# A change to a kernel

A Trainium2 kernel in Tile for eight cores. Each change is traced through the code before it is run; then its result is given, and at the end why.

## The inputs

From the reference program:

~~~python
kernel_name = 'mk_cond_seq_d1_seqx_r2_45b632'
~~~

The reference program's inputs, by name, type and shape, before any split over the cores:

~~~text
x: bfloat16 [2, 2048, 512]
cond_1024: bfloat16 [2, 512]
L0_cond_Wqkv: bfloat16 [512, 1536]
L0_cond_Wproj: bfloat16 [512, 512]
L0_cond_bproj: bfloat16 [512]
L0_cond_W1: bfloat16 [512, 2048]
L0_cond_b1: bfloat16 [2048]
L0_cond_W2: bfloat16 [2048, 512]
L0_cond_b2: bfloat16 [512]
L0_cond_g1: bfloat16 [512]
L0_cond_be1: bfloat16 [512]
L0_cond_g2: bfloat16 [512]
L0_cond_be2: bfloat16 [512]
L0_cond_Wada: bfloat16 [512, 3072]
L0_cond_bada: bfloat16 [3072]
~~~

## The kernel

This version passes the check below.

~~~python
from contextlib import ExitStack
import concourse.bass as bass
from concourse import mybir
from concourse.kernels.custom_comms.operand import DstId, remote_transfer
from concourse.libnrt import TRN2_NUM_CORES_PER_NODE, PhysicalAddress, get_dma_mask_from_physical, logical_to_physical_core_id
BF = mybir.dt.bfloat16
F32 = mybir.dt.float32
I32 = mybir.dt.int32
ALU = mybir.AluOpType
ACTF = mybir.ActivationFunctionType
ENG = mybir.EngineType
GROUPS = [list(range(8))]
D = 512
T = 2048
SCALE = 32.0 ** -0.5
NP = 6
ROW_SUM = (1e-26, 1e30)
def input_shard_spec():
    return {"x": (None, None, None)}
def gather_plan(node_parity):
    phys = [logical_to_physical_core_id(lg, node_parity, trn_type="TRN2") for lg in range(TRN2_NUM_CORES_PER_NODE)]
    plan = {}
    for lg, ph in enumerate(phys):
        root = phys[lg - lg % 8]
        plan[ph] = (lg % 8, root, get_dma_mask_from_physical(ph, root))
    arrivals = {}
    for rank, root, mask in plan.values():
        arrivals[root] = arrivals.get(root, 0) + bin(mask).count("1")
    return plan, arrivals
LAT = 0.2
class Model:
    def __init__(self, **start):
        self.t = start
        self.bank_free = [0.0, 0.0]
        self.bank_open = [False, False]
        self.tasks = []
    def op(self, eng, dur, ready=0.0):
        self.t[eng] = max(self.t[eng], ready) + dur
        return self.t[eng] + LAT
    def pe(self, n, cols, ready=0.0):
        return self.op("PE", n * (cols / 2073 + 0.016), ready)
    def bank(self, n=2):
        free = [f for f, o in zip(self.bank_free[:n], self.bank_open) if not o]
        return min(free) if free else None
    def take(self, n=2):
        i = min((f, -i, i) for i, (f, o) in enumerate(zip(self.bank_free[:n], self.bank_open)) if not o)[2]
        self.bank_open[i] = True
        return i
    def give(self, i, at):
        self.bank_open[i] = False
        self.bank_free[i] = at
    def add(self, rank, gen):
        task = [rank, gen, next(gen, None)]
        if task[2]:
            self.tasks.append(task)
            self.tasks.sort(key=lambda e: e[0])
    def advance(self, task):
        task[2] = next(task[1], None)
        if task[2] is None:
            self.tasks.remove(task)
    def has_work(self):
        for task in self.tasks:
            r = task[2][0]()
            if task[0] >= 10 and task[2][1] and r is not None and r <= self.t["PE"] + 0.5:
                return True
        return False
    def run(self, warm_up, hurry, until=lambda: False):
        while self.tasks and not until():
            now = self.t["PE"]
            pick, later, near = None, None, None
            limit = hurry()
            for task in self.tasks:
                ready, cost, eng = task[2]
                r = ready()
                if r is None:
                    continue
                if cost == 0:
                    if r <= now + 0.1 and (eng is None or self.t[eng] <= now + 0.3):
                        pick = task
                        break
                elif r <= now + 0.05:
                    if task[0] < 10 or limit is None or now + cost <= limit:
                        pick = task
                        break
                    near = near or task
                    continue
                if later is None or r < later[0]:
                    later = (r, task)
            if pick is None:
                if later is None and near is None:
                    raise RuntimeError("the schedule is stuck")
                if later is None:
                    pick = near
                else:
                    idle = min(later[0] - now - 0.1, 0.6)
                    if idle > 0.35:
                        warm_up(int(idle / 0.27))
                        self.t["PE"] = now + 0.27 * int(idle / 0.27)
                        continue
                    pick = later[1]
            self.advance(pick)
def kernel(tc, ins, outs):
    nc = tc.nc
    x, cond = ins["x"], ins["cond_1024"]
    Wqkv, Wproj, bproj = ins["L0_cond_Wqkv"], ins["L0_cond_Wproj"], ins["L0_cond_bproj"]
    W1, b1, W2, b2 = ins["L0_cond_W1"], ins["L0_cond_b1"], ins["L0_cond_W2"], ins["L0_cond_b2"]
    g1, be1, g2, be2 = ins["L0_cond_g1"], ins["L0_cond_be1"], ins["L0_cond_g2"], ins["L0_cond_be2"]
    Wada, bada = ins["L0_cond_Wada"], ins["L0_cond_bada"]
    out = outs[0]
    pid = nc.partition_id()
    bsel = nc.snap(nc.s_assert_within(pid >> 2, 0, 1))
    hg = nc.snap(nc.s_assert_within(pid & 3, 0, 3))
    with ExitStack() as es:
        cst = es.enter_context(tc.sbuf_pool(name="cst", bufs=1))
        wk = es.enter_context(tc.sbuf_pool(name="wk", bufs=2))
        ppool = es.enter_context(tc.sbuf_pool(name="pp", bufs=NP))
        ps_av = es.enter_context(tc.psum_pool(name="ps_av", bufs=1))
        ps_g = es.enter_context(tc.psum_pool(name="ps_g", bufs=1))
        M = Model(PE=22.5, ACT=22.0, DVE=23.5, POOL=23.5)
        n_g = [0]
        def g_tile(shape, dtype, name, i=None):
            if i is None:
                n_g[0] += 1
                i = n_g[0] % 2
            if i > 1:
                t = spare[i // 2 - 1][:, i % 2, :]
                return t if len(shape) == 2 else t.rearrange("p (a b) -> p a b", a=shape[1])
            return ps_g.tile(shape, dtype, name=name, tag=f"g{i}")
        spare = []
        rows = cst.tile([24, 128], BF, name="rows")
        r4 = lambda ap: ap.rearrange("(k c) -> k c", c=128)
        xb = cst.tile([128, 16, D], BF, name="xb")
        xv = x.rearrange("b (n p) f -> b p n f", p=128)[bass.ds(bsel, 1)].rearrange("b p n f -> (b p) n f")
        wada = cst.tile([128, 4, 1024], BF, name="wada", tag="early")
        wadb = cst.tile([128, 4, 2048], BF, name="wadb", tag="big")
        wadav = Wada.rearrange("(k p) n -> p k n", p=128)
        wq = cst.tile([128, 4, 3, 128], BF, name="wq")
        wqv = Wqkv.rearrange("(k p) (j h c) -> p k j h c", p=128, j=3, c=128)
        nc.sync.dma_start(out=xb[:, 0:4, :], in_=xv[:, 0:4, :])
        nc.sync.dma_start(out=wada[:, :, 0:512], in_=wadav[:, :, 0:512])
        nc.scalar.dma_start(out=rows[0:8, :], in_=cond.rearrange("b (k c) -> (b k) c", c=128))
        nc.scalar.dma_start(out=rows[8:16, :], in_=r4(bada[0:1024]))
        nc.scalar.dma_start(out=rows[16:20, :], in_=r4(g1))
        nc.scalar.dma_start(out=rows[20:24, :], in_=r4(be1))
        nc.scalar.preload_act_table_set("natural_log_exp_and_others")
        nc.sync.dma_start(out=wada[:, :, 512:1024], in_=wadav[:, :, 512:1024])
        for j in (1, 0, 2):
            nc.sync.dma_start(out=wq[:, :, j, :], in_=wqv[:, :, j, bass.ds(hg, 1), :].rearrange("p k h c -> p k (h c)"))
        nc.sync.dma_start(out=xb[:, 4:8, :], in_=xv[:, 4:8, :])
        for c in range(2, 4):
            nc.sync.dma_start(out=xb[:, 4 * c:4 * c + 4, :], in_=xv[:, 4 * c:4 * c + 4, :])
        nc.sync.dma_start(out=wadb[:], in_=wadav[:, :, 1024:3072])
        b1r = cst.tile([16, 128], BF, name="b1r")
        nc.sync.dma_start(out=b1r[:], in_=r4(b1))
        vecs = cst.tile([128, 8, D], BF, name="vecs")
        nc.sync.dma_start(out=vecs[:, 0:4, :], in_=bada[1024:3072].rearrange("(o n f) -> o n f", o=1, f=D).broadcast_to([128, 4, D]))
        for i, v in enumerate((bproj, b2, g2, be2)):
            nc.sync.dma_start(out=vecs[:, 4 + i, :], in_=v.rearrange("(o f) -> o f", o=1).broadcast_to([128, D]))
        xr = cst.tile([128, 4, D], BF, name="xr")
        for b in range(2):
            src = x[b].rearrange("(q s a) f -> s a q f", q=4, s=8)[bass.ds(pid, 1)].rearrange("s a q f -> (s a) q f")
            nc.sync.dma_start(out=xr[64 * b:64 * b + 64], in_=src)
        wp = cst.tile([128, 4, D], BF, name="wp")
        nc.sync.dma_start(out=wp[:], in_=Wproj.rearrange("(k p) n -> p k n", p=128))
        w1 = cst.tile([128, 4, 2048], BF, name="w1")
        w2 = cst.tile([128, 16, D], BF, name="w2")
        ident = cst.tile([128, 128], BF, name="ident")
        nc.gpsimd.memset(ident[:], 0.0)
        nc.gpsimd.affine_select(out=ident[:], in_=ident[:], pattern=[[-1, 128]], compare_op=ALU.not_equal, fill=1.0, base=0, channel_multiplier=1)
        cap = cst.tile([128, 4, 128], BF, name="cap")
        nc.gpsimd.memset(cap[:], 3e38)
        nc.gpsimd.affine_select(out=cap[:], in_=cap[:], pattern=[[0, 4], [1, 128]], compare_op=ALU.is_ge, fill=0.0, base=0, channel_multiplier=-1)
        vv = cst.tile([128, 16, 4, 33], BF, name="vv")
        nc.gpsimd.memset(vv[:, :, :, 32:33], 1.0)
        epsc = cst.tile([128, 1], F32, name="epsc")
        nc.vector.memset(epsc[:], 1e-5)
        ones = cst.tile([128, 1], BF, name="ones")
        nc.vector.memset(ones[:], 1.0)
        mhalf = cst.tile([128, 4], F32, name="mhalf")
        nc.gpsimd.memset(mhalf[:], -0.5)
        zero = cst.tile([128, 512], BF, name="zero")
        nc.vector.memset(zero[:], 0.0)
        es.enter_context(tc.manual_schedule(engines={ENG.PE, ENG.Activation, ENG.DVE, ENG.Pool, ENG.SP}))
        def warm_up(n):
            free = M.bank()
            if free is None:
                return
            i = M.take()
            M.give(i, free)
            warm = g_tile([128, 512], F32, "warm", i)
            for _ in range(n):
                nc.tensor.matmul(warm[:], lhsT=zero[:, 0:128], rhs=zero[:], start=True, stop=True)
        def ln_stats(src, st):
            for i, t in enumerate(src):
                nc.vector.bn_stats(st[0][:, i, :], t)
            for i, t in enumerate(src):
                nc.vector.bn_aggr(st[1][:, i, :], st[0][:, i, :])
        def ln_rstd(st, act=False):
            if act:
                nc.scalar.activation(st[2][:], st[1][:, :, 1], ACTF.Ln, bias=epsc[:])
                nc.scalar.activation(st[2][:], st[2][:], ACTF.Exp, scale=-0.5)
                return
            nc.gpsimd.tensor_scalar(st[2][:], st[1][:, :, 1], 1e-5, None, op0=ALU.add)
            nc.gpsimd.tensor_tensor(st[2][:], st[2][:], mhalf[:, 0:st[2].shape[1]], ALU.pow)
        def ln_shift(st):
            nc.vector.scalar_tensor_tensor(st[3][:], st[1][:, :, 0], -1.0, st[2][:], ALU.mult, ALU.mult)
        def ln_tiles(n):
            return [wk.tile([128, n, 6], F32, name=f"st{n}"), wk.tile([128, n, 2], F32, name=f"mv{n}"),
                    wk.tile([128, n], F32, name=f"rs{n}"), wk.tile([128, n], F32, name=f"nm{n}")]
        def normalise(c, st, tiles):
            for i in tiles:
                nc.vector.tensor_scalar(xb[:, 4 * c + i, :], xb[:, 4 * c + i, :], st[2][:, i:i + 1], st[3][:, i:i + 1], op0=ALU.mult, op1=ALU.add)
        def part(st, lo, hi):
            return [t[:, lo:hi] for t in st]
        qT = cst.tile([128, T], BF, name="qT")
        kT = cst.tile([128, T], BF, name="kT")
        warm_up(4)
        tp = g_tile([128, 24], BF, "tp")
        nc.tensor.transpose(tp[:], rows[:], ident[0:24, 0:24])
        warm_up(9)
        cols = cst.tile([128, 24], F32, name="cols")
        nc.vector.tensor_copy(cols[:], tp[:])
        sgm = cst.tile([128, 8], F32, name="sgm")
        nc.vector.tensor_scalar(sgm[:], cols[:, 0:8], -80.0, None, op0=ALU.max)
        nc.scalar.activation(sgm[:], sgm[:], ACTF.Exp, scale=-1.0)
        nc.vector.tensor_scalar(sgm[:], sgm[:], 1.0, None, op0=ALU.add)
        nc.vector.reciprocal(sgm[:], sgm[:])
        sil = cst.tile([128, 2, 4], BF, name="sil")
        nc.vector.tensor_tensor(sil[:].rearrange("p b k -> p (b k)"), cols[:, 0:8], sgm[:], ALU.mult)
        st0 = ln_tiles(4)
        for lo in (0, 2):
            ln_stats([xb[:, lo + i, :] for i in range(2)], part(st0, lo, lo + 2))
            ln_rstd(part(st0, lo, lo + 2), act=True)
        for lo in (0, 2):
            ln_shift(part(st0, lo, lo + 2))
            normalise(0, st0, (lo,))
            i = lo + 1
            nc.scalar.activation(xb[:, i, :], xb[:, i, :], ACTF.Identity, scale=st0[2][:, i:i + 1], bias=st0[3][:, i:i + 1])
        mps = g_tile([128, 8, 2], F32, "mps")
        for ct in range(8):
            for k in range(4):
                nc.tensor.matmul(mps[:, ct, :], lhsT=wada[:, k, 128 * ct:128 * ct + 128], rhs=sil[:, :, k], start=(k == 0), stop=(k == 3))
        moda = cst.tile([128, 8], F32, name="moda")
        nc.vector.tensor_tensor(moda[:], mps[:, :, bass.ds(bsel, 1)].rearrange("p c o -> p (c o)"), cols[:, 8:16], ALU.add)
        G1 = cst.tile([128, 4], F32, name="G1")
        S1 = cst.tile([128, 4], F32, name="S1")
        nc.vector.scalar_tensor_tensor(G1[:], moda[:, 4:8], 1.0, cols[:, 16:20], ALU.add, ALU.mult)
        nc.vector.scalar_tensor_tensor(S1[:], moda[:, 4:8], 1.0, cols[:, 20:24], ALU.add, ALU.mult)
        nc.vector.tensor_tensor(S1[:], S1[:], moda[:, 0:4], ALU.add)
        xmT0 = wk.tile([128, 4, 512], BF, name="xmT")
        def modulate(c, dst, ct, t_ps):
            if c < 2 and ct % 2:
                nc.scalar.activation(dst, t_ps, ACTF.Identity, scale=G1[:, ct:ct + 1], bias=S1[:, ct:ct + 1])
            else:
                nc.vector.tensor_scalar(dst, t_ps, G1[:, ct:ct + 1], S1[:, ct:ct + 1], op0=ALU.mult, op1=ALU.add)
        with tc.psum_pool(name="ps_t", bufs=1) as ps_t:
            t4 = [ps_t.tile([128, 512], BF, name=f"t4{ct}") for ct in range(4)]
            for i in range(4):
                for ct in range(4):
                    nc.tensor.transpose(t4[ct][:, 128 * i:128 * i + 128], xb[:, i, 128 * ct:128 * ct + 128], ident[:])
            for ct in range(4):
                modulate(0, xmT0[:, ct, :], ct, t4[ct][:])
        ps_s = es.enter_context(tc.psum_pool(name="ps_s", bufs=1))
        pk = g_tile([128, 512], F32, "pk")
        pq = g_tile([128, 512], F32, "pq")
        for k in range(4):
            nc.tensor.matmul(pk[:], lhsT=wq[:, k, 1, :], rhs=xmT0[:, k, :], start=(k == 0), stop=(k == 3))
            nc.tensor.matmul(pq[:], lhsT=wq[:, k, 0, :], rhs=xmT0[:, k, :], start=(k == 0), stop=(k == 3))
        st1 = ln_tiles(4)
        ln_stats([xb[:, 4 + i, :] for i in range(2)], part(st1, 0, 2))
        nc.scalar.activation(kT[:, 0:512], pk[:], ACTF.Copy)
        nc.vector.tensor_copy(qT[:, 0:512], pq[:])
        ln_rstd(part(st1, 0, 2), act=True)
        ln_stats([xb[:, 6 + i, :] for i in range(2)], part(st1, 2, 4))
        ln_shift(part(st1, 0, 2))
        normalise(1, st1, (0, 1))
        at = {}
        def when(*keys):
            def ready():
                return max((at[k] for k in keys), default=0.0) if all(k in at for k in keys) else None
            return ready
        def with_bank(*keys):
            def ready():
                r, f = when(*keys)(), M.bank()
                return None if r is None or f is None else max(r, f)
            return ready
        def any_bank(*keys):
            def ready():
                r, f = when(*keys)(), M.bank(6)
                return None if r is None or f is None else max(r, f)
            return ready
        def now():
            return 0.0
        at["loaded"] = 0.0
        def v_proj(c, xmT):
            yield with_bank(("xm", c)), 0.26, None
            g = M.take()
            p = g_tile([128, 4, 128], F32, "v_ps", g)
            for i in range(4):
                if i:
                    yield now, 0.26, None
                for k in range(4):
                    nc.tensor.matmul(p[:, i, :], lhsT=xmT[:, k, 128 * i:128 * i + 128], rhs=wq[:, k, 2, :], start=(k == 0), stop=(k == 3))
                e = M.pe(4, 128)
            nc.vector.tensor_copy(vv[:, 4 * c:4 * c + 4, :, 0:32], p[:].rearrange("p t (h d) -> p t h d", h=4))
            at["v", c] = M.op("DVE", 0.6, e)
            M.give(g, at["v", c])
        def prep(c, arrival):
            at["x", c] = arrival
            st = ln_tiles(4)
            for lo in (0, 2):
                for i in (lo, lo + 1):
                    yield when(("x", c), ("n", 1) if c == 2 else ("q", 2)), 0, "DVE"
                    nc.vector.bn_stats(st[0][:, i, :], xb[:, 4 * c + i, :])
                    M.op("DVE", 0.6)
                for i in (lo, lo + 1):
                    nc.vector.bn_aggr(st[1][:, i, :], st[0][:, i, :])
                e = M.op("DVE", 0.2)
            ln_rstd(st)
            at["rstd", c] = M.op("POOL", 1.1, e)
            yield when(("rstd", c)), 0, "DVE"
            ln_shift(st)
            e = M.op("DVE", 0.2)
            for i in range(4):
                eng, name, dur = (nc.vector, "DVE", 0.33)
                eng.tensor_scalar(xb[:, 4 * c + i, :], xb[:, 4 * c + i, :], st[2][:, i:i + 1], st[3][:, i:i + 1], op0=ALU.mult, op1=ALU.add)
                e = M.op(name, dur, e)
            at["n", c] = e
        silr = cst.tile([128, 4, 2, 64], BF, name="silr")
        def prep1():
            yield now, 0, None
            ln_rstd(part(st1, 2, 4), act=True)
            e = M.op("ACT", 0.5)
            at["rstd", 1] = e
            yield when(("rstd", 1)), 0, None
            ln_shift(part(st1, 2, 4))
            normalise(1, st1, (2, 3))
            at["n", 1] = M.op("DVE", 0.8, e)
            nc.vector.tensor_copy(silr[:], sil[:].rearrange("p b (k o) -> p k b o", o=1).to_broadcast([128, 4, 2, 64]))
            M.op("DVE", 0.35)
        def evacuate(dst, src, e):
            if M.t["ACT"] < M.t["DVE"]:
                nc.scalar.activation(dst, src, ACTF.Copy)
                return M.op("ACT", 0.5, e)
            nc.vector.tensor_copy(dst, src)
            return M.op("DVE", 0.6, e)
        def qkv(c):
            xmT = None
            for cc in (0, 2):
                yield with_bank(("n", c)), 0.26, None
                if xmT is None:
                    xmT = wk.tile([128, 4, 512], BF, name="xmT")
                g = M.take()
                t_ps = g_tile([128, 2, 512], BF, "t_ps2", g)
                for ct in (cc, cc + 1):
                    if ct > cc:
                        yield now, 0.26, None
                    for i in range(4):
                        nc.tensor.transpose(t_ps[:, ct - cc, 128 * i:128 * i + 128], xb[:, 4 * c + i, 128 * ct:128 * ct + 128], ident[:])
                    e = M.pe(4, 128)
                for ct in (cc, cc + 1):
                    modulate(c, xmT[:, ct, :], ct, t_ps[:, ct - cc, :])
                    e = M.op("ACT" if c < 2 and ct % 2 else "DVE", 0.66 if c < 2 and ct % 2 else 0.46, e)
                M.give(g, e)
            at["xm", c] = e
            for j, dst in ((1, kT), (0, qT)):
                yield with_bank(("xm", c)), 0.26, None
                g = M.take()
                p = g_tile([128, 512], F32, "qk_ps", g)
                for k in range(4):
                    if k:
                        yield now, 0.26, None
                    nc.tensor.matmul(p[:], lhsT=wq[:, k, j, :], rhs=xmT[:, k, :], start=(k == 0), stop=(k == 3))
                    e = M.pe(1, 512)
                e = evacuate(dst[:, 512 * c:512 * c + 512], p[:], e)
                M.give(g, e)
            at["q", c] = e
            yield from v_proj(c, xmT)
        plans = [gather_plan(0), gather_plan(1)]
        n_arms = TRN2_NUM_CORES_PER_NODE if plans[0] == plans[1] else 4 * TRN2_NUM_CORES_PER_NODE
        mod = {}
        def token_mods():
            at["wadb"] = 33.0
            m = []
            for i in range(4):
                yield with_bank("wadb", ("q", 2)), 0.26, None
                g = M.take()
                p = g_tile([128, 512], F32, "m_ps", g)
                for k in range(4):
                    if k:
                        yield now, 0.26, None
                    nc.tensor.matmul(p[:], lhsT=silr[:, k].rearrange("p b o -> p (b o)"), rhs=wadb[:, k, 512 * i:512 * i + 512], start=(k == 0), stop=(k == 3))
                    e = M.pe(1, 512)
                t = cst.tile([128, 512], F32 if i != 1 else BF, name=f"mt{i}")
                nc.vector.tensor_tensor(t[:], p[:], vecs[:, i, :], ALU.add)
                e = M.op("DVE", 0.6, e)
                M.give(g, e)
                m.append(t)
            yield with_bank(), 0.1, None
            g = M.take()
            tb = g_tile([128, 16], BF, "tb", g)
            nc.tensor.transpose(tb[:], b1r[:], ident[0:16, 0:16])
            nc.vector.tensor_copy(b1c[:], tb[:])
            M.give(g, M.op("DVE", 0.1, M.pe(1, 16)))
            gta, shm, scm, gtm = m
            G2 = cst.tile([128, 512], BF, name="G2")
            S2 = cst.tile([128, 512], BF, name="S2")
            gb = cst.tile([128, 512], F32, name="gb")
            gb2 = cst.tile([128, 512], F32, name="gb2")
            xg = cst.tile([128, 4, 512], F32, name="xg", tag="early")
            nc.gpsimd.tensor_tensor(gb[:], gta[:], vecs[:, 4, :], ALU.mult)
            nc.gpsimd.tensor_tensor(xg[:, 0, :], xr[:, 0, :], gb[:], ALU.add)
            at["xg"] = M.op("POOL", 2.3, e)
            yield now, 0, "DVE"
            nc.vector.scalar_tensor_tensor(G2[:], scm[:], 1.0, vecs[:, 6, :], ALU.add, ALU.mult)
            M.op("DVE", 0.6)
            yield now, 0, "DVE"
            nc.vector.scalar_tensor_tensor(S2[:], scm[:], 1.0, vecs[:, 7, :], ALU.add, ALU.mult)
            M.op("DVE", 0.6)
            yield now, 0, "DVE"
            nc.vector.tensor_tensor(S2[:], S2[:], shm[:], ALU.add)
            at["mods"] = max(M.op("DVE", 0.35), at["xg"])
            nc.gpsimd.tensor_tensor(gb2[:], gtm[:], vecs[:, 5, :], ALU.mult)
            for q in range(1, 4):
                nc.gpsimd.tensor_tensor(xg[:, q, :], xr[:, q, :], gb[:], ALU.add)
            M.op("POOL", 4.4)
            mod.update(gta=gta, gtm=gtm, G2=G2, S2=S2, xg=xg, gb2=gb2)
        b1c = cst.tile([128, 16], F32, name="b1c")
        oins, ch = {}, {}
        def proj(qb):
            yield with_bank("mods", ("o", qb), ("xn", qb - 1)), 0.5, None
            oin = oins[qb]
            g = M.take()
            t_ps = g_tile([128, 8, 64], BF, "t_ps", g)
            for r in range(8):
                nc.tensor.transpose(t_ps[:, r, :], oin[:, r, :], ident[0:64, 0:64])
            e = M.pe(8, 128)
            oT = wk.tile([128, 4, 2, 64], BF, name="oT", bufs=3)
            nc.vector.tensor_copy(oT[:], t_ps[:].rearrange("p (b h) a -> p h b a", b=2))
            e = M.op("DVE", 0.4, e)
            M.give(g, e)
            at["oT", qb] = e
            yield any_bank(("oT", qb)), 0.26, None
            g = M.take(6)
            p = g_tile([128, 512], F32, "pr_ps", g)
            for h in range(4):
                if h:
                    yield now, 0.26, None
                nc.tensor.matmul(p[:], lhsT=oT[:, h].rearrange("p b a -> p (b a)"), rhs=wp[:, h, :], start=(h == 0), stop=(h == 3))
                e = M.pe(1, 512)
            x2 = wk.tile([128, 512], F32, name="x2")
            nc.vector.tensor_tensor(x2[:], p[:], mod["gta"][:], ALU.mult)
            e = M.op("DVE", 0.6, e)
            M.give(g, e)
            nc.vector.tensor_tensor(x2[:], x2[:], mod["xg"][:, qb, :], ALU.add)
            st = ln_tiles(1)
            ln_stats([x2[:]], st)
            e = M.op("DVE", 1.5)
            ln_rstd(st)
            x2b = wk.tile([128, 512], F32, name="x2b", bufs=4)
            nc.gpsimd.tensor_tensor(x2b[:], x2[:], mod["gb2"][:], ALU.add)
            at["rs2", qb] = M.op("POOL", 1.0, e)
            M.op("POOL", 1.1)
            yield when(("rs2", qb)), 0, None
            ln_shift(st)
            xn = wk.tile([128, 512], BF, name="xn2", bufs=3)
            nc.vector.tensor_scalar(xn[:], x2[:], st[2][:], st[3][:], op0=ALU.mult, op1=ALU.add)
            nc.vector.tensor_tensor(xn[:], xn[:], mod["G2"][:], ALU.mult)
            nc.vector.tensor_tensor(xn[:], xn[:], mod["S2"][:], ALU.add)
            at["xn", qb] = M.op("DVE", 1.4, at["rs2", qb])
            ch[qb] = dict(xn=xn, x2b=x2b)
            yield with_bank(("xn", qb)), 0.3, None
            g = M.take()
            t_ps = g_tile([128, 4, 128], BF, "t_ps", g)
            for ct in range(4):
                nc.tensor.transpose(t_ps[:, ct, :], xn[:, 128 * ct:128 * ct + 128], ident[:])
            e = M.pe(4, 128)
            xT = wk.tile([128, 4, 128], BF, name="xT", bufs=4)
            nc.vector.tensor_copy(xT[:], t_ps[:])
            at["xT", qb] = M.op("DVE", 0.35, e)
            M.give(g, at["xT", qb])
            ch[qb]["xT"] = xT
        hs = []
        def w1_part(qb, half, g4):
            xT = ch[qb]["xT"]
            g = M.take(6)
            hp = g_tile([128, 4, 128], F32, "h_ps", g)
            for i in range(4):
                if i:
                    yield now, 0.26, None
                ht = 4 * g4 + i
                for k in range(4):
                    nc.tensor.matmul(hp[:, i, :], lhsT=w1[:, k, 128 * ht:128 * ht + 128], rhs=xT[:, k, :], start=(k == 0), stop=(k == 3))
                e = M.pe(4, 128)
            if half is None:
                for i in range(4):
                    ht = 4 * g4 + i
                    nc.scalar.activation(hT[:, 3, ht, :], hp[:, i, :], ACTF.Gelu, bias=b1c[:, ht:ht + 1])
                e = M.op("ACT", 1.0, e)
                at["h", qb, g4] = e
            else:
                bias = b1c[:, 4 * g4:4 * g4 + 4].rearrange("p (g o) -> p g o", o=1).to_broadcast([128, 4, 128])
                nc.vector.tensor_tensor(hs[0][:, half, 4 * g4:4 * g4 + 4, :], hp[:], bias, ALU.add)
                e = M.op("DVE", 0.6, e)
            M.give(g, e)
            return e
        def ffn1(qb, half):
            for g4 in range(4):
                yield any_bank(("xT", qb), "w1"), 0.26, None
                if not hs:
                    hs.append(cst.tile([128, 3, 16, 128], F32, name="hs", tag="big"))
                e = yield from w1_part(qb, half, g4)
            at["hs", qb] = e
        def send(qb, ps):
            n = len(ps)
            w = D // n
            Y = (xb[:, 0:8, :], xb[:, 8:16, :], vecs[:], xb[:, 0:8, :])[qb]
            ov = [out[b].rearrange("(q s a) f -> q a s f", q=4, s=8)[qb] for b in range(2)]
            with tc.collective(replica_groups=GROUPS, shared_outs=[Y], sems=1 + n) as cc:
                entered = cc.remote_sem_update_broadcast(cc.sems[n]).ins
                for i, p in enumerate(ps):
                    c = slice(w * i, w * i + w)
                    y1 = wk.tile([128, 512], F32, name="y1")
                    nc.vector.tensor_tensor(y1[:, c], p[:, 0:w], mod["gtm"][:, c], ALU.mult)
                    y = wk.tile([128, w], BF, name=f"yo{n}", bufs=2 * n)
                    nc.vector.tensor_tensor(y[:], y1[:, c], ch[qb]["x2b"][:, c], ALU.add)
                    for arm in tc.SwitchCoreId([ENG.Pool], n=n_arms):
                        plan, arrivals = plans[arm.node_id_4 & 1]
                        rank, root, mask = plan[arm.pa.phys]
                        to = PhysicalAddress.from_phys(root)
                        cc.remote_dma_fused([remote_transfer(dst_ids=[DstId(rid=to.rid, pnc=to.pnc)], dma_engine_mask=mask,
                                                             remote_sem=cc.sems[i].sem, src=y[:], dst=Y[:, rank, c])])
                        if rank == 0:
                            cc.wait_inc(cc.sems[i], arrivals[root], acquire=[Y[:, :, c]])
                    if i == 0:
                        cc.wait_inc(cc.sems[n], entered.remote_sem_inc(), acquire=[Y])
                    for b in range(2):
                        nc.sync.dma_start(out=ov[b][:, :, c], in_=Y[64 * b:64 * b + 64, :, c])
        hT = cst.tile([128, 4, 16, 128], BF, name="hT")
        def w2_part(p, half, ks, c=slice(0, D)):
            for k in ks:
                nc.tensor.matmul(p, lhsT=hT[:, half, k, :], rhs=w2[:, k, c], start=(k == 0), stop=(k == 15))
                e = M.pe(1, c.stop - c.start)
            return e
        def ffn2(qb, half):
            yield any_bank(("hT", qb), "w2"), 0.26, None
            g = M.take(6)
            p = g_tile([128, 512], F32, "y_ps", g)
            for k in range(16):
                if k:
                    yield now, 0.26, None
                e = w2_part(p[:], half, range(k, k + 1))
            at["y", qb] = e
            send(qb, [p])
            M.give(g, M.op("DVE", 1.2, e))
        halves = [(qb, j, a) for qb in range(4) for j in range(4 * qb + 4) for a in range(2)]
        s_half = [ps_s.tile([128, 2, 512], F32, name=f"s{a}", tag=f"s{a}") for a in range(2)]
        Ps, avs = {}, {}
        def first(n):
            qb, j, a = halves[n]
            return max(0, 128 * (j - 4 * qb))
        def qk_ready(n):
            qb, j, a = halves[n]
            if ("q", qb) not in at or (n >= NP and ("pv", n - NP) not in at):
                return None
            return max(at["q", qb], at["exp", n - 2] if n > 1 else 0.0)
        next_qk = [0]
        def paired(qb, j):
            if (qb, j) not in modes:
                modes[qb, j] = M.has_work() and (qb < 3 or j < 5)
            return modes[qb, j]
        modes = {}
        def qk_gen():
            for n, (qb, j, a) in enumerate(halves):
                q0 = first(n)
                w = 512 - q0
                if n == 14:
                    nc.scalar.dma_start(out=w1[:], in_=W1.rearrange("(k p) n -> p k n", p=128))
                    at["w1"] = M.t["ACT"] + 9.0
                if n == 32:
                    nc.scalar.dma_start(out=w2[:], in_=W2.rearrange("(k p) n -> p k n", p=128))
                    at["w2"] = M.t["ACT"] + 9.0
                both = paired(qb, j)
                if a and both:
                    continue
                last = n + 1 if both else n
                next_qk[0] = last
                yield (lambda: qk_ready(last)), w / 2073 + 0.11, None
                for m in range(n, last + 1):
                    for h in (2 * (m % 2), 2 * (m % 2) + 1):
                        nc.tensor.matmul(s_half[m % 2][:, h % 2, q0:512], lhsT=kT[32 * h:32 * h + 32, 128 * j:128 * j + 128],
                                         rhs=qT[32 * h:32 * h + 32, 512 * qb + q0:512 * qb + 512], start=True, stop=True,
                                         tile_position=(32 * h, 0))
                e = M.op("PE", w / 2073 + 0.11)
                for m in range(n, last + 1):
                    P = ppool.tile([128, 2, 512], BF, name="P")
                    Ps[m] = P
                    nc.scalar.activation(P[:, :, q0:512], s_half[m % 2][:, :, q0:512], ACTF.Exp, scale=SCALE)
                    at["exp", m] = M.op("ACT", 0.06 + w / 600, e)
            next_qk[0] = None
            spare.extend(ps_s.tile([128, 2, 512], F32, name=f"x{a}", tag=f"s{a}") for a in range(2))
            M.bank_free += [at["exp", n - 1]] * 2 + [at["exp", n]] * 2
            M.bank_open += [False] * 4
        def hurry():
            n = next_qk[0]
            r = None if n is None else qk_ready(n)
            return None if r is None else max(r, M.t["ACT"] - 0.6) + 0.15
        def mask_gen():
            for n, (qb, j, a) in enumerate(halves):
                if j < 4 * qb:
                    continue
                yield when(("exp", n)), 0, None
                P, q0 = Ps[n], first(n)
                nc.vector.tensor_tensor(P[:, :, q0:q0 + 128], P[:, :, q0:q0 + 128], cap[:, 0:2], ALU.min)
                at["mask", n] = M.op("DVE", 0.2, at["exp", n])
        def pv_gen():
            at["av", -1] = 0.0
            for n, (qb, j, a) in enumerate(halves):
                d = j - 4 * qb
                m = (4 - max(d, 0)) * 2
                yield when(("mask" if d >= 0 else "exp", n), ("v", j // 4), ("av", qb - 1)), 0.025 * m + 0.1, None
                if j == 0 and a == 0:
                    avs[qb] = [ps_av.tile([128, 2, 4, 33], F32, name=f"av{i}", tag=f"av{i}") for i in range(2)]
                P = Ps.pop(n)
                for i in range(max(d, 0), 4):
                    for h in (2 * a, 2 * a + 1):
                        nc.tensor.matmul(avs[qb][i // 2][:, i % 2, h, :], lhsT=P[:, h - 2 * a, 128 * i:128 * i + 128], rhs=vv[:, j, h, :],
                                         start=(j == 0 and i % 2 == 0 and h == 0), stop=(d == i), skip_group_check=True)
                e = M.op("PE", 0.025 * m + 0.1)
                at["pv", n] = e
                if d == 3 and a == 1:
                    finish_block(qb)
                    at["av", qb] = M.op("DVE", 2.2, e)
                    at["o", qb] = at["av", qb] + 3.0
        inv = cst.tile([128, 4, 4, 4, 1], F32, name="inv")
        def share_guard():
            flat = inv[:].rearrange("p b t h o -> p (b t h o)")
            ok = cst.tile([128, 64], F32, name="ok")
            nc.vector.tensor_scalar(ok[:], flat, 1.0 / ROW_SUM[0], None, op0=ALU.is_le)
            nc.vector.scalar_tensor_tensor(ok[:], flat, 1.0 / ROW_SUM[1], ok[:], ALU.is_ge, ALU.mult)
            cnt = cst.tile([128, 16], BF, name="cnt")
            nc.vector.memset(cnt[:], 0.0)
            with nc.allow_low_precision("counts up to 64"):
                nc.vector.reduce_sum(cnt[:, 0:1], ok[:], axis=mybir.AxisListType.X)
            every = cst.tile([128, 8, 16], BF, name="every")
            with tc.collective(replica_groups=GROUPS, shared_outs=[every[:]], sems=1) as cc:
                inc = cc.remote_dma_broadcast_einops(every[:], cnt[:], remote_sem=cc.sems[0], repeat="R p f -> S p R f")
                cc.wait_inc(cc.sems[0], inc, acquire=[every[:]])
            return every
        def guard_count(every):
            p = g_tile([1, 128], F32, "cnt_ps")
            nc.tensor.matmul(p[:], lhsT=ones[:], rhs=every[:].rearrange("p r f -> p (r f)"), start=True, stop=True)
            tot = cst.tile([1, 1], I32, name="tot")
            with nc.allow_low_precision("a whole number below 2^24"):
                nc.vector.reduce_sum(tot[:], p[:], axis=mybir.AxisListType.X)
            return tot
        def finish_block(qb):
            av = avs.pop(qb)
            o = wk.tile([64, 4, 2, 4, 32], BF, name="o")
            for i in range(2):
                rc = inv[:, qb, 2 * i:2 * i + 2]
                nc.vector.reciprocal(rc, av[i][:, :, :, 32:33])
                for g in range(2):
                    r = slice(64 * g, 64 * g + 64)
                    nc.vector.tensor_tensor(o[:, 2 * i:2 * i + 2, g], av[i][r, :, :, 0:32], rc[r].to_broadcast([64, 2, 4, 32]), ALU.mult)
            exchange(qb, o)
        def exchange(qb, o):
            oin = wk.tile([64, 8, 128], BF, name="oin")
            with tc.collective(replica_groups=GROUPS, shared_outs=[oin[:]], sems=1) as cc:
                inc = cc.remote_dma_broadcast_einops(oin[:], o[:].rearrange("p t i h d -> p (t i) (h d)"), remote_sem=cc.sems[0],
                                                     rearrange="R p S c -> S p R c")
                cc.wait_inc(cc.sems[0], inc, acquire=[oin[:]])
            oins[qb] = oin
        def gelu(half):
            nc.scalar.activation(hT[:, half].rearrange("p b c -> p (b c)"), hs[0][:, half].rearrange("p b c -> p (b c)"), ACTF.Gelu)
            return M.op("ACT", 1.76)
        def gelus():
            yield when(("hs", 0), ("hs", 1), ("xT", 2)), 0, None
            M.op("ACT", 1.3, max(at["hs", 0], at["hs", 1]))
            for i in range(2):
                at["hT", i] = gelu(i)
            if next_qk[0] is not None:
                nc.scalar.preload_act_table_set("natural_log_exp_and_others")
                M.op("ACT", 1.3)
                yield when(("hs", 2), ("exp", len(halves) - 1)), 0, None
                M.op("ACT", 1.3)
            yield when(("hs", 2)), 0, None
            at["hT", 2] = gelu(2)
        def tail():
            for g4 in range(4):
                yield any_bank(("xT", 3), "w1"), 0.26, None
                yield from w1_part(3, None, g4)
            p3 = [ps_av.tile([128, 256], F32, name=f"y3{i}", tag=f"av{i}") for i in range(2)]
            lo, hi = slice(0, 256), slice(256, 512)
            for i, (c, g4) in enumerate(((lo, 0), (hi, 0), (lo, 1), (hi, 1), (lo, 2), (hi, 2), (lo, 3), (hi, 3))):
                yield when(("h", 3, g4)), 0.53, None
                w2_part(p3[i % 2][:], 3, range(4 * g4, 4 * g4 + 4), c)
            send(3, p3)
            total.append(guard_count(every[0]))
        total, every = [], []
        def guard():
            yield now, 0, None
            every.append(share_guard())
            M.op("DVE", 0.6)
        def after(*keys):
            yield when(*keys), 0, None
        def chain(*gens):
            for g in gens:
                yield from g
        at["xm", 0] = at["q", 0] = at["xn", -1] = 0.0
        M.add(0, mask_gen())
        M.add(1, qk_gen())
        M.add(2, pv_gen())
        M.add(3, gelus())
        M.add(5, chain(proj(3), guard()))
        M.add(45, chain(after(("xT", 3)), tail()))
        M.add(10, chain(v_proj(0, xmT0), qkv(1), qkv(2), qkv(3)))
        M.add(4, prep1())
        M.add(11, chain(prep(2, 23.5), prep(3, 25.0)))
        M.add(12, token_mods())
        for qb in range(3):
            M.add(21 + qb, proj(qb))
            M.add(31 + qb, ffn1(qb, qb))
        for qb in range(3):
            M.add(41 + qb, ffn2(qb, qb))
        M.run(warm_up, hurry)
        def attention_with_max(qb):
            o = wk.tile([64, 4, 2, 4, 32], BF, name="o")
            for i in range(4):
                qt = 4 * qb + i
                n = 128 * (qt + 1)
                for h in range(4):
                    hp = slice(32 * h, 32 * h + 32)
                    s = hs[0][:, 1].rearrange("p b c -> p (b c)")
                    for c in range(0, n, 512):
                        w = min(n - c, 512)
                        p = spare[c // 512 % 2]
                        nc.tensor.matmul(p[:, 0, 0:w], lhsT=qT[hp, n - 128:n], rhs=kT[hp, c:c + w],
                                         start=True, stop=True, tile_position=(32 * h, 0))
                        nc.vector.tensor_copy(s[:, c:c + w], p[:, 0, 0:w])
                    nc.vector.tensor_tensor(s[:, n - 128:n], s[:, n - 128:n], bound[:], ALU.min)
                    m = wk.tile([128, 1], F32, name="row_max")
                    nc.vector.reduce_max(m[:], s[:, 0:n], axis=mybir.AxisListType.X)
                    nc.vector.tensor_scalar(m[:], m[:], -SCALE, None, op0=ALU.mult)
                    Pf = hT[:, 1].rearrange("p b c -> p (b c)")
                    nc.scalar.activation(Pf[:, 0:n], s[:, 0:n], ACTF.Exp, scale=SCALE, bias=m[:])
                    av = ps_av.tile([128, 33], F32, name="av_max", tag=f"av{h % 2}")
                    for c in range(0, qt + 1, 4):
                        ts = range(c, min(c + 4, qt + 1))
                        t_ps = g_tile([128, 4, 128], BF, "t_ps")
                        for t in ts:
                            nc.tensor.transpose(t_ps[:, t - c, :], Pf[:, 128 * t:128 * t + 128], ident[:])
                        PT = wk.tile([128, 4, 128], BF, name="PT")
                        nc.vector.tensor_copy(PT[:, 0:len(ts)], t_ps[:, 0:len(ts)])
                        for t in ts:
                            nc.tensor.matmul(av[:], lhsT=PT[:, t - c, :], rhs=vv[:, t, h, :], start=(t == 0), stop=(t == qt))
                    rc = wk.tile([128, 1], F32, name="rc_max")
                    nc.vector.reciprocal(rc[:], av[:, 32:33])
                    for g in range(2):
                        r = slice(64 * g, 64 * g + 64)
                        nc.vector.tensor_scalar(o[:, i, g, h, :], av[r, 0:32], rc[r], None, op0=ALU.mult)
            exchange(qb, o)
        in_range = nc.values_load(total[0][0:1, 0:1], min_val=0, max_val=8 * 128 * 64)
        with tc.If(in_range < 8 * 128 * 64):
            bound = cst.tile([128, 128], F32, name="bound")
            nc.gpsimd.memset(bound[:], 3e38)
            nc.gpsimd.affine_select(out=bound[:], in_=bound[:], pattern=[[-1, 128]], compare_op=ALU.is_ge, fill=-3e38, base=0, channel_multiplier=1)
            for qb in range(4):
                nc.scalar.preload_act_table_set("natural_log_exp_and_others")
                attention_with_max(qb)
                M.bank_open = [False] * 6
                at.update({("o", qb): 0.0, ("hT", 0): 0.0})
                for _ in chain(proj(qb), ffn1(qb, 0)):
                    pass
                gelu(0)
                for _ in ffn2(qb, 0):
                    pass
~~~

## The check

Each version is built for the chip and then run in the instruction-level simulator with its race detector on. The run must end, and the outputs must be finite and agree with the reference within bounds. A version can fail by a data race, a semaphore race, a deadlock, NaN or inf, wrong values, a read of memory that it has not written, or a refusal by the build. The simulator fills memory that was never written with NaN and refuses most reads of bytes that still belong to an earlier tile. Tile gives a tile its slot at its first write; tiles of one tag take their slots in the order in which the code first writes them, while other ready work may be reordered; a deadlock over slots is found when the kernel is built. The race detector takes semaphore waits and drains, with what follows from them, as order. Queue order serves between TensorE's matmuls and transposes, except in the row-tile case below; on another engine it does not order a compute instruction's write after an earlier compute instruction's read, whatever the distance. It also counts as data races, when nothing orders them, two engines on one PSUM bank and 32-partition quadrant, reads included; two matmuls from different row tiles of one tiling mode into one bank and quadrant; and two Pool instructions in which different Q7 cores both read or both write the same 16 partitions, the cores being counted from each operand's start partition. A wait on an engine's compute instruction covers its earlier compute instructions. Most reads of SBUF or PSUM bytes last written under another tensor's name are refused, padding included.

## Change 1, to the kernel above

~~~diff
--- before.py
+++ after.py
@@ -511,31 +511,42 @@
                     hs.append(cst.tile([128, 3, 16, 128], F32, name="hs", tag="big"))
                 e = yield from w1_part(qb, half, g4)
             at["hs", qb] = e
-        def send(qb, ps):
-            n = len(ps)
-            w = D // n
-            Y = (xb[:, 0:8, :], xb[:, 8:16, :], vecs[:], xb[:, 0:8, :])[qb]
-            ov = [out[b].rearrange("(q s a) f -> q a s f", q=4, s=8)[qb] for b in range(2)]
-            with tc.collective(replica_groups=GROUPS, shared_outs=[Y], sems=1 + n) as cc:
-                entered = cc.remote_sem_update_broadcast(cc.sems[n]).ins
-                for i, p in enumerate(ps):
-                    c = slice(w * i, w * i + w)
-                    y1 = wk.tile([128, 512], F32, name="y1")
-                    nc.vector.tensor_tensor(y1[:, c], p[:, 0:w], mod["gtm"][:, c], ALU.mult)
-                    y = wk.tile([128, w], BF, name=f"yo{n}", bufs=2 * n)
-                    nc.vector.tensor_tensor(y[:], y1[:, c], ch[qb]["x2b"][:, c], ALU.add)
-                    for arm in tc.SwitchCoreId([ENG.Pool], n=n_arms):
-                        plan, arrivals = plans[arm.node_id_4 & 1]
-                        rank, root, mask = plan[arm.pa.phys]
-                        to = PhysicalAddress.from_phys(root)
-                        cc.remote_dma_fused([remote_transfer(dst_ids=[DstId(rid=to.rid, pnc=to.pnc)], dma_engine_mask=mask,
-                                                             remote_sem=cc.sems[i].sem, src=y[:], dst=Y[:, rank, c])])
-                        if rank == 0:
-                            cc.wait_inc(cc.sems[i], arrivals[root], acquire=[Y[:, :, c]])
-                    if i == 0:
-                        cc.wait_inc(cc.sems[n], entered.remote_sem_inc(), acquire=[Y])
-                    for b in range(2):
-                        nc.sync.dma_start(out=ov[b][:, :, c], in_=Y[64 * b:64 * b + 64, :, c])
+        class Gather:
+            def __init__(self, ys):
+                self.stack = ExitStack()
+                self.ys = ys
+                self.cc = self.stack.enter_context(tc.collective(replica_groups=GROUPS, shared_outs=ys, sems=1 + len(ys)))
+                self.entered = self.cc.remote_sem_update_broadcast(self.cc.sems[len(ys)]).ins
+                self.sent = 0
+            def send(self, qb, p, c):
+                cc, i, Y = self.cc, self.sent, self.ys[self.sent]
+                self.sent += 1
+                w = c.stop - c.start
+                y1 = wk.tile([128, 512], F32, name="y1")
+                nc.vector.tensor_tensor(y1[:, c], p, mod["gtm"][:, c], ALU.mult)
+                y = wk.tile([128, w], BF, name=f"yo{w}", bufs=3)
+                nc.vector.tensor_tensor(y[:], y1[:, c], ch[qb]["x2b"][:, c], ALU.add)
+                for arm in tc.SwitchCoreId([ENG.Pool], n=n_arms):
+                    plan, arrivals = plans[arm.node_id_4 & 1]
+                    rank, root, mask = plan[arm.pa.phys]
+                    to = PhysicalAddress.from_phys(root)
+                    cc.remote_dma_fused([remote_transfer(dst_ids=[DstId(rid=to.rid, pnc=to.pnc)], dma_engine_mask=mask,
+                                                         remote_sem=cc.sems[i].sem, src=y[:], dst=Y[:, rank, :])])
+                    if rank == 0:
+                        cc.wait_inc(cc.sems[i], arrivals[root], acquire=[Y])
+                if i == 0:
+                    cc.wait_inc(cc.sems[len(self.ys)], self.entered.remote_sem_inc(), acquire=self.ys)
+                for b in range(2):
+                    ov = out[b].rearrange("(q s a) f -> q a s f", q=4, s=8)[qb][:, :, c]
+                    nc.sync.dma_start(out=ov, in_=Y[64 * b:64 * b + 64])
+                if self.sent == len(self.ys):
+                    self.stack.close()
+        gathers = []
+        def open_gather():
+            yield when("guard"), 0, None
+            last = [wk.tile([128, 8, 256], BF, name="ylast", tag="xmT") for _ in range(2)]
+            gathers.append(Gather([xb[:, 0:8, :], xb[:, 8:16, :], vecs[:], last[0][:], last[1][:]]))
+            at["gather"] = 0.0
         hT = cst.tile([128, 4, 16, 128], BF, name="hT")
         def w2_part(p, half, ks, c=slice(0, D)):
             for k in ks:
@@ -550,8 +561,9 @@
                 if k:
                     yield now, 0.26, None
                 e = w2_part(p[:], half, range(k, k + 1))
+            yield when("gather"), 0, None
             at["y", qb] = e
-            send(qb, [p])
+            gathers[-1].send(qb, p[:], slice(0, D))
             M.give(g, M.op("DVE", 1.2, e))
         halves = [(qb, j, a) for qb in range(4) for j in range(4 * qb + 4) for a in range(2)]
         s_half = [ps_s.tile([128, 2, 512], F32, name=f"s{a}", tag=f"s{a}") for a in range(2)]
@@ -692,16 +704,19 @@
                 yield from w1_part(3, None, g4)
             p3 = [ps_av.tile([128, 256], F32, name=f"y3{i}", tag=f"av{i}") for i in range(2)]
             lo, hi = slice(0, 256), slice(256, 512)
+            yield when(("y", 0), ("y", 1), ("y", 2)), 0, None
             for i, (c, g4) in enumerate(((lo, 0), (hi, 0), (lo, 1), (hi, 1), (lo, 2), (hi, 2), (lo, 3), (hi, 3))):
                 yield when(("h", 3, g4)), 0.53, None
                 w2_part(p3[i % 2][:], 3, range(4 * g4, 4 * g4 + 4), c)
-            send(3, p3)
+            gathers[-1].send(3, p3[0][:], lo)
+            gathers[-1].send(3, p3[1][:], hi)
             total.append(guard_count(every[0]))
         total, every = [], []
         def guard():
             yield now, 0, None
             every.append(share_guard())
             M.op("DVE", 0.6)
+            at["guard"] = 0.0
         def after(*keys):
             yield when(*keys), 0, None
         def chain(*gens):
@@ -712,7 +727,7 @@
         M.add(1, qk_gen())
         M.add(2, pv_gen())
         M.add(3, gelus())
-        M.add(5, chain(proj(3), guard()))
+        M.add(5, chain(proj(3), guard(), open_gather()))
         M.add(45, chain(after(("xT", 3)), tail()))
         M.add(10, chain(v_proj(0, xmT0), qkv(1), qkv(2), qkv(3)))
         M.add(4, prep1())
@@ -773,5 +788,6 @@
                 for _ in chain(proj(qb), ffn1(qb, 0)):
                     pass
                 gelu(0)
+                gathers.append(Gather([xb[:, 8 * (qb % 2):8 * (qb % 2) + 8, :]]))
                 for _ in ffn2(qb, 0):
                     pass
~~~

### Trace

1. The diff, in order.
- `send` becomes class `Gather`: one collective with `sems=1 + len(ys)`, kept open over several sends. `y` takes tag `yo{w}` with `bufs=3`.
- `open_gather`: two tiles `ylast` [128, 8, 256] BF under `tag="xmT"`, and five targets: two halves of `xb`, `vecs`, two `ylast`.
- `ffn2`: a wait for `"gather"` before the send, while its PSUM bank is held.
- `tail`: a wait for the three `("y", ...)` keys, then two sends of 256 columns.
- `guard` sets `at["guard"]`; `open_gather` is chained after it.
- The fallback opens a one-target `Gather` before each `ffn2`.

2. Shapes. In `ffn2`, `p[:]` is [128, 512] and `c` is 0:512; `Y[:, rank, :]` is [128, 512], like `y`. In `tail`, `p3[i][:]` is [128, 256], `y1[:, c]` is 256 wide, `Y[:, rank, :]` of `ylast` is [128, 256]. The store moves [64, 8, 256] into `out[b]...[qb][:, :, c]`, also [64, 8, 256]. The vector operations read PSUM at most once each and write SBUF. The shapes agree.

3. Which send takes which target? `self.ys[self.sent]` follows the order of the calls. Three `ffn2` sends take indices 0, 1, 2. `tail` waits for all three `y` keys; `ffn2` sets its key and calls `send` without a yield between, so the tail takes 3 and 4, the `ylast` tiles. The schedule is the same Python on every core, so indices agree across cores.

4. Semaphores. With five targets there are six; data uses 0 to 4, `entered` uses 5. Each data semaphore serves one send, waited for by rank 0 with `arrivals[root]`. Semaphore 5 is waited for once, at `i == 0`. In the fallback, `len(ys)` is 1: semaphores 0 and 1, closed after the one send. No wait can be met by another send's increments.

5. Nested collectives? `exchange(3)` comes from `finish_block(3)`, which precedes `proj(3)` through `("o", 3)`; `share_guard` comes before `at["guard"]`. `open_gather` follows both in the chain. In the fallback, `exchange` precedes the new `Gather`. No other collective opens inside.

6. Are the `xb` and `vecs` targets still being read when it opens? `xb` is last read by the transposes of `qkv(3)`. `vecs` is last read in `token_mods`, which sets `"mods"`; `proj(3)` needs it. The passing code had the same targets declared as `shared_outs`, and these now carry those earlier accesses as their predecessors. The `ylast` slots follow the `xmT` of `qkv(2)` and `qkv(3)`, last read by `v_proj`; no cycle over slots, since attention ends before the gather.

7. Space. `ylast` is 8 * 256 * 2 = 4096 bytes, the same as `xmT`: no growth. `yo`: before 2 * 1024 + 4 * 512 = 4096; now 3 * 1024 + 3 * 512 = 4608, so 512 more. Total per partition with 32-byte rounding: `cst` 149088 (the `big` slot 24576, `xb`, `w1`, `w2`, `hT` 16384 each, the rest smaller), `wk` 50432, `pp` 12288; sum 211808. The Trainium skill gives about 208 KiB usable, 212992. It fits by about 1 KiB.

8. PSUM banks held by `ffn2`. After its sixteen matmuls it yields on `"gather"` without `M.give`. `take(6)` picks the earliest-free bank, often one of the two `g` banks, and `proj(3)` needs one of those through `with_bank`. If `ffn2(0)` and `ffn2(1)` both took `g` banks before `proj(3)` started, `with_bank` would return None for good, and `run` would raise "the schedule is stuck". Whether this occurs depends on the model's times, and settling it means running the whole model: `hT` 0 and 1 come in the middle of the last query block, and `proj(3)` needs its bank about 5 microseconds after the last PV. Possible, not certain.

9. Who writes `ylast`? `plan[arm.pa.phys]` gives `root`, and every core's `remote_transfer` goes to `DstId` of that root only, into `Y[:, rank, :]`. So ranks 0 to 7 fill all eight rows of `ylast` on the rank 0 core. On ranks 1 to 7 no instruction writes a byte of it: `open_gather` only creates the tiles, and there is no memset.

10. Who reads it? `for b in range(2): ... nc.sync.dma_start(out=ov, in_=Y[64 * b:64 * b + 64])` stands outside the `SwitchCoreId` arm and outside `if rank == 0`, so all eight cores read all 128 partitions of `Y`. For indices 0 to 2 a non-root core reads `xb` or `vecs`, which it wrote itself under that name: old but valid bytes. The passing code kept to those for all its sends; its last one used `xb[:, 0:8, :]`.

11. For indices 3 and 4 a non-root core reads `ylast`, whose slot last held `xmT` tiles written by `modulate`. Does the `acquire` help? `wait_inc(cc.sems[len(self.ys)], ..., acquire=self.ys)` orders later reads after the wait, but moves no data. The bytes still carry `xmT`'s name, and the check refuses most reads of bytes last written under another tensor's name. How the collective might mark `shared_outs` in the simulator is not printed; the printed lines show no write.

12. The rest. `y` slots: three `yo512` serve three sends, and two of the three `yo256` serve the tail. The fallback reuses `yo512` after the main collective has closed. Its targets alternate halves of `xb`, written under its own name. `p3` stays in the `av` banks, as before.

13. Weighing. The read of `ylast` on ranks 1 to 7 happens on every schedule that builds, at the first half of the tail's send. The held `g` banks could stop the build earlier but depend on modelled times. The forecast is a refused read of another tile's data.

Verdict before the run: it reads memory that it has not written, or goes out of bounds (chance of passing: 14 in 100).

### Result

The version read memory that it had not written, or went out of bounds.

~~~text
concourse.bass_interp.WorkerFailure: Worker process crashed during simulation: 2 (exit code 1), 3 (exit code 1), 4 (exit code 1), 5 (exit code 1), 6 (exit code 1), 7 (exit code 1), 8 (exit code 1)
Worker 2 raised RuntimeError: Attempt to read data for sbuf tensor ylast_2056 (id: 193) accessed memory that's potentially conflicting with
- xmT_654 (line 352, id: 71)
E
~~~

## Trying a fix

Steps 9 to 11 hold: worker 2's message names ylast_2056 (id 193) over xmT_654 (line 352, id 71); workers 2 to 8 crashed, and its end is cut. Both ylast tiles need a local write before the collective opens; the other targets already have one, the fallback's included.

~~~diff
--- before.py
+++ after.py
@@ -546,4 +546,6 @@
             yield when("guard"), 0, None
             last = [wk.tile([128, 8, 256], BF, name="ylast", tag="xmT") for _ in range(2)]
+            for t in last:
+                nc.gpsimd.memset(t[:], 0.0)
             gathers.append(Gather([xb[:, 0:8, :], xb[:, 8:16, :], vecs[:], last[0][:], last[1][:]]))
             at["gather"] = 0.0
~~~

Each memset fills all 4096 bytes per partition under the name ylast on every core, and it stands before Gather, so the opening signal should follow it and no arriving row should be overwritten. Slots, tags and semaphores do not change, and the last xmT readers ran before attention ended. What remains is a race or semaphore fault in the long collective that the crash hid, which weighs less than the closed fault. Chance of passing: 82 in 100.

The patched version passed the check.

The run confirms that both `ylast` tiles now count as written on every core; it was not run on a chip. The patch ends the refused read: bytes that another tile owned become zeros under the tile's own name. The rows that the seven other cores store stay meaningless, and on the root the arrivals fill every row, so the patch mends no output that counts; it makes the read legal for the check. No part of the change is given up. The opening of the gather now also follows two Pool memsets, on the root too, where arrivals replace the zeros.

## Why change 1 failed

The deciding rule comes from the check: most reads of bytes last written under another tensor's name are refused, and the store's read of `ylast` is one of them. A declaration in `shared_outs` or `acquire` orders accesses and writes nothing. Before the change the targets were `xb` and `vecs`, which each core had written under those names.

On a chip the stale read would put finite stale data where those seven cores' output is already meaningless, just as old `xb` or `vecs` bytes are stored for the other sends.

The trace in hindsight. The forecast before the run was right; steps 9 to 11 decided it.

In step 6, the second half of the sentence "The passing code had the same targets declared as `shared_outs`, and these now carry those earlier accesses as their predecessors" rests on builder behaviour not printed; that `send` used the same `xb` and `vecs` targets is plain from the code.

The message settles step 8's doubt: the simulation started, so "the schedule is stuck" was not raised, and the patched version keeps that held bank. It settles step 11's open point too: the collective gives non-root cores no write that counts.

To carry over. When a gather's target moves from a buffer that every core has written to a fresh tile, check whether cores that receive nothing still run a store or another instruction that reads it.
